# A change to a kernel

A Trainium2 kernel in raw Bass. Each change is traced through the code before it is run; then its result is given, and at the end why.

## The inputs

The reference program's inputs, by name, type and shape:

~~~text
L0_attn_x: float32 [4, 512, 128]
L0_attn_W_in: float32 [128, 128]
L0_attn_b_in: float32 [128]
L0_attn_log_A: float32 [128]
L0_attn_B_vec: float32 [128]
L0_attn_C: float32 [128, 128]
L0_attn_D: float32 [128]
L0_ffn_w_gate: float32 [352, 128]
L0_ffn_w_up: float32 [352, 128]
L0_ffn_w_down: float32 [128, 352]
L1_attn_Wq: float32 [128, 1024]
L1_attn_Wk: float32 [128, 1024]
L1_attn_Wv: float32 [128, 1024]
L1_attn_pre_proj: float32 [16, 16]
L1_attn_post_proj: float32 [16, 16]
L1_attn_mem_k: float32 [16, 16, 64]
L1_attn_mem_v: float32 [16, 16, 64]
L1_attn_Wo: float32 [1024, 128]
L1_attn_bo: float32 [128]
L1_ffn_w12: float32 [8, 256, 128]
L1_ffn_w3: float32 [8, 128, 128]
L1_ffn_shared_w1: float32 [512, 128]
L1_ffn_shared_w2: float32 [512, 128]
L1_ffn_shared_w3: float32 [128, 512]
L1_ffn_router_w: float32 [8, 128]
L1_ffn_expert_bias: float32 [8]
~~~

## The kernel

This version passes the check below. Parts that the changes do not touch are left out, as marked.

~~~python
import concourse.bass as bass
from concourse import mybir
from contextlib import ExitStack
F32 = mybir.dt.float32
I32 = mybir.dt.int32
BF16 = mybir.dt.bfloat16
ALU = mybir.AluOpType
ACT = mybir.ActivationFunctionType
AX = mybir.AxisListType
P = 128
B, T, D = 4, 512, 128
TT = T // P
FI, QB = 352, 16
FCH = [(0, 128), (128, 128), (256, 96)]
H, DH, MEM, TOPK = 16, 64, 16, 64
C = H * DH // P
HD = D + MEM
PART = P // H
PAIRS = P // PART * HD
NE, RH, SH = 8, 128, 4
UNITS = NE + SH
W = MEM + T
NT = [MEM + P * (t + 1) for t in range(TT)]
OFF = [sum(NT[:t]) for t in range(TT)]
STOT = sum(NT)
HEADS = B * H
TURNS = [(t, jt) for jt in range(TT) for t in range(jt, TT)]
DOWN = 2.0 ** -64
HIDDEN = -2.0 ** -4
LOW = -3e38
REST = 0x7FFFFFFF
TWO = 0x40000000
LEAST = 2.0 ** -126
WIN = 8
AIM = TOPK - 0.5
GAIN = 0.7
BELOW = -16.0
SAMPLE = (48, 128)
EPS = 1e-5
def mix_jobs():
    for i in range(2):
        for lo in range(0, PAIRS, 512):
            yield i, lo, min(PAIRS, lo + 512)
    yield 2, 0, 2 * D
ORDER = [(b, u) for pair in ((0, 1), (2, 3)) for us in (range(SH), range(SH, UNITS)) for b in pair for u in us]
def unit(i):
    return ORDER[i]
def last_unit(b):
    return ORDER.index((b, UNITS - 1))
def mixed_layers_kernel(nc, xT, W_in, b_in, log_A, B_vec, Cm, Dv, w_gate, w_up, w_down, WqT, WkT, WvT,
                        pre, post, memkT, memvT, Wo, bo, w12T, w3T, s1T, s2T, s3T, rwT, ebias, steer, outT):
    ctx = ExitStack()
    with ctx:
        def sb(name, shape, dt=F32):
            return ctx.enter_context(nc.sbuf_tensor(name, shape, dt))
        def pb(name, cols):
            return ctx.enter_context(nc.psum_tensor(name, [P, cols], F32))
        names = {}
        def sem(name):
            if name not in names:
                names[name] = ctx.enter_context(nc.semaphore(name))
            return names[name]
# ... lines 63 to 67 left out
        earlier = sb("earlier", [P, NE, NE])
# ... lines 69 to 89 left out
        AT, G = per_head[0][:, :, 0:D], per_head[0][:, :, D:HD]
        Bw, UmT = per_head[1][:, :, 0:D], per_head[1][:, :, D:HD]
        um_turned = sb("um_turned", [P, H, MEM])
        heads_store = [nc.dram_tensor(f"heads_store{i}", [P, H * HD], F32, kind="Internal").ap() for i in range(2)]
        mixed_store = [nc.dram_tensor(f"mixed_store{i}", [P, PAIRS], F32, kind="Internal").ap() for i in range(2)]
# ... lines 95 to 106 left out
        rstd = sb("rstd", [P, B * TT])
        hsilu = sb("hsilu", [P, 2, FI])
        qmax = sb("qmax", [P, TT * FI // QB])
        qrec = sb("qrec", [P, TT * FI // QB])
        turned = sb("turned", [P, 7, T])
        hqT = turned[:, 0:6, :].rearrange("p (a k) n -> p a k n", a=2)
        diag = turned[:, 0:B, :]
        diag3 = [turned[:, i, :] for i in (6, 0, 1, 2)]
        Y = [sb(f"Y{i}", [P, W]) for i in range(2)]
        U_st = [turned[:, 3 + i, :].rearrange("p (t d) -> p t d", t=TT) for i in range(2)]
        PT = turned[:, 0:3, :].rearrange("p i n -> p (i n)")[:, 0:P * len(TURNS)]
        mem_w = sb("mem_w", [P, TT, H, MEM])
        memT = turned[:, 5:7, :]
        Sx = [sb(f"Sx{i}", [P, TT, W]) for i in range(2)]
        Ex = [sb(f"Ex{i}", [P, TT, W]) for i in range(2)]
        h_tok = [x[:, :, :].rearrange("p t n -> p (t n)")[:, 0:TT * FI].rearrange("p (t f) -> p t f", t=TT) for x in Sx + Ex]
        work = sb("work", [P, TT, W])
        qe = work[:, :, :].rearrange("p t n -> p (t n)")[:, 0:TT * FI]
        mixed_flat = mixed[:, :]
        def tiles_of(flat):
            return [flat[:, OFF[t]:OFF[t] + NT[t]] for t in range(TT)]
        y = [tiles_of(mixed_flat[:, STOT * i:STOT * i + STOT]) for i in range(2)]
        near = tiles_of(mixed_flat[:, 2 * STOT:3 * STOT])
        steer_s = sb("steer_s", [P, 6, TT])
        size = [sb(f"size{i}", [P, TT]) for i in range(2)]
        cf = [sb(f"cf{i}", [P, 5, TT]) for i in range(2)]
        moved = sb("moved", [P, TT])
        nthr = [[sb(f"nthr{i}_{k}", [P, TT]) for k in range(2)] for i in range(2)]
        spread = sb("spread", [P, TT, P])
        above = sb("above", [P, TT])
        signs = sb("signs", [P, TT])
        least = sb("least", [P, 1])
        over = [sb(f"over{i}", [P, TT]) for i in range(2)]
        unread = [sb(f"unread{i}", [P, STOT], BF16) for i in range(3)]
        away = sb("away", [P, TT])
        away2 = sb("away2", [P, TT])
        flips = sb("flips", [P, TT], I32)
        odd2 = sb("odd2", [P, 2 * WIN])
        top = sb("top", [P, TT, WIN])
        further = sb("further", [P, TT, WIN])
        pick = sb("pick", [P, TT, 2 * WIN])
        vk_far = sb("vk_far", [P, TT])
        picked_top = sb("picked_top", [P, TT, WIN])
        vk = sb("vk", [P, TT])
        yk = sb("yk", [P, TT])
        hits = sb("hits", [1, 2 + TT], I32)
        top_all = sb("top_all", [P, 8])
        rmax = [sb(f"rmax{i}", [P, TT]) for i in range(2)]
        nmax = [sb(f"nmax{i}", [P, TT]) for i in range(2)]
        rsum = sb("rsum", [P, TT])
        rinv = [sb(f"rinv{i}", [P, TT]) for i in range(2)]
        RT = B * TT
        score = sb("score", [P, RT, NE])
        sbias = sb("sbias", [P, RT, NE])
        cmpg = Sx[0][:, :, :].rearrange("p t n -> p (t n)")[:, 0:TT * NE * NE].rearrange("p (t a c) -> p t a c", t=TT, a=NE)
        cmpe = Sx[1][:, :, :].rearrange("p t n -> p (t n)")[:, 0:TT * NE * NE].rearrange("p (t a c) -> p t a c", t=TT, a=NE)
        diag4 = [x[:, :, :].rearrange("p t n -> p (t n)")[:, TT * NE * NE + k * T:TT * NE * NE + k * T + T] for x in Sx for k in range(2)]
        rank = sb("rank", [P, TT, NE])
        gate = sb("gate", [P, TT, NE])
        gates = sb("gates", [P, RT, 3 * NE], BF16)
        gT = [x[0:3 * NE, 0:T] for x in unread]
        mo_s = Ex[0][:, 0:2, 0:T]
        mo_h = Ex[1][:, 0:2, 0:T]
        bA = pb("bA", 512)
        bBC = pb("bBC", 1024)
        bE = pb("bE", 512)
        bFGI = pb("bFGI", 1536)
        bF, bG, bI = (bFGI[:, 512 * i:512 * i + 512] for i in range(3))
        bH = pb("bH", 512)
        quad = [bA[:, :], bBC[:, 0:512], bBC[:, 512:1024], bI]
        scores_in = [bA[:, 0:NT[0]], bA[:, OFF[1]:OFF[1] + NT[1]], bBC[:, 0:NT[2]], bBC[:, 512 - MEM:1024]]
        hits_in = bA[0:1, 512 - 2 * TT * WIN:512].rearrange("p (t k) -> p t k", t=TT)
        ln4_bank = [bBC[:, 0:512], bBC[:, 512:1024], bA[:, :], bF]
        half_bank = [(bBC[:, 0:512], bI), (bA[:, :], bBC[:, 512:1024])]
        ln3_bank = [bH[:, :], bF, bG, bI]
        octo = quad + [bE[:, :], bF, bG, bH[:, :]]
        block = ctx.enter_context(nc.Block())
        mm = nc.tensor.matmul
        loads = {
            "w_small": [(win_s[:, :], W_in), (c_s[:, :], Cm), (vecs[:, 0:1], b_in), (vecs[:, 1:2], log_A),
                        (vecs[:, 2:3], B_vec), (vecs[:, 3:4], Dv), (vecs[:, 4:5], bo), (steer_s[:, :, :], steer)],
            "w_fp4": [(wg_raw[:, i, 0:2, :], w[0:256, :].rearrange("(c p) d -> p c d", p=P))
                      for i, w in enumerate((w_gate, w_up))]
                     + [(wg_raw[0:96, i, 2, :], w[256:352, :]) for i, w in enumerate((w_gate, w_up))]
                     + [(wd_raw[:, :], w_down)],
            "w_qk": [(wq_s[:, :, :], WqT), (wk_s[:, :, :], WkT), (mk_s[:, :, :], memkT)],
            "w_vo": [(wv_s[:, :, :], WvT), (wo_s[:, :, :], Wo), (mv_s[:, :, :], memvT)],
            "w_mix": [(spread_heads[i][H * k:H * k + H, H * k:H * k + H], w) for i, w in enumerate((pre, post)) for k in range(PART)],
            "w_moe": [(w12_s[:, :, :], w12T), (w3_s[:, :, :], w3T), (s1_s[:, :], s1T), (s2_s[:, :], s2T),
                      (s3_s[:, :, :], s3T), (rw_s[:, :], rwT), (eb_s[:, :], ebias.broadcast_to((P, NE)))],
        }
        LOADED = {k: 16 * len(v) for k, v in loads.items()}
        @block.sync
        def _(sp):
            for b in range(B):
                sp.dma_start(xr[:, b, :], xT[b, :, :]).then_inc(sem(f"x_loaded{b}"), 16)
            for key in ("w_small", "w_qk", "w_fp4", "w_vo", "w_mix"):
                if key == "w_mix":
                    sp.wait_ge(sem("heads_zeroed"), 1)
                for dst, src in loads[key]:
                    sp.dma_start(dst, src).then_inc(sem(key), 16)
            for i in range(2):
                sp.wait_ge(sem("heads_copied"), 6 * i + 6)
                sp.dma_start(heads_store[i], per_head[i][:, :, :].rearrange("p h n -> p (h n)")).then_inc(sem(f"heads_stored{i}"), 16)
            for i in range(2):
                sp.wait_ge(sem(f"heads_stored{i}"), 16)
                for k in range(PART):
                    rows = slice(H * k, H * k + H)
                    sp.dma_start(turned_heads[i][rows, :].rearrange("p (s n) -> p s n", n=HD),
                                 heads_store[i][rows, :].rearrange("s (h n) -> h s n", n=HD)).then_inc(sem(f"heads_turned{i}"), 16)
            for dst, src in loads["w_moe"]:
                sp.dma_start(dst, src).then_inc(sem("w_moe"), 16)
            for i in range(2):
                sp.wait_ge(sem("mix_copied"), 5 * i + 5)
                sp.dma_start(mixed_store[i], turned_heads[i]).then_inc(sem(f"mix_stored{i}"), 16)
                sp.wait_ge(sem(f"mix_stored{i}"), 16)
# ... lines 223 to 230 left out
        def _(pe):
# ... lines 232 to 264 left out
            def means(q, sequences):
                for b in sequences:
                    if q == 0:
                        pe.wait_ge(sem(f"x_loaded{b}"), 16)
                    else:
                        pe.wait_ge(sem("res_ready"), b + 1)
                    mm(quad[b], mean_w[:, :], xr[:, b, :], start=True, stop=True).then_inc(sem("ln_mean"), 1)
            def deviations(q):
                for b in range(B):
                    pe.wait_ge(sem("ln_sq"), B * q + b + 1)
                    for t in range(TT):
                        last = mm(quad[b][:, t:t + 1], sq[:, b, t * P:t * P + P], mean_w[:, 0:1], start=True, stop=True)
                    last.then_inc(sem("ln_var"), 1)
                for b in range(B):
                    pe.wait_ge(sem("ln_diag"), B * q + b + 1)
                    mm(quad[b], ones_w[:, :], diag[:, b, :], start=True, stop=True).then_inc(sem("ln_wide"), 1)
# ... lines 281 to 312 left out
            def gate_up(b, tiles):
                pe.wait_ge(sem("xqT_copied"), b + 1)
                for t in tiles:
                    i = TT * b + t
                    if i >= 2:
                        pe.wait_ge(sem("h_tok_done"), i - 1)
                    mm(quad[i % 2][:, 0:FI], sq[:, b, t * P:t * P + P], guT[:, 0, :], start=True, stop=True)
                    mm(quad[2 + i % 2][:, 0:FI], sq[:, b, t * P:t * P + P], guT[:, 1, :], start=True, stop=True).then_inc(sem("gu_done"), 1)
# ... lines 321 to 332 left out
            def mean3(b):
                pe.wait_ge(sem("res_ready"), B + b + 1)
                mm(ln3_bank[b], mean_w[:, :], xr[:, b, :], start=True, stop=True).then_inc(sem("ln_mean"), 1)
            def var3(b):
                pe.wait_ge(sem("ln_sq"), 2 * B + b + 1)
                for t in range(TT):
                    last = mm(ln3_bank[b][:, t:t + 1], sq[:, b, t * P:t * P + P], mean_w[:, 0:1], start=True, stop=True)
                last.then_inc(sem("ln_var"), 1)
            def wide3(b):
                pe.wait_ge(sem("ln_diag"), 2 * B + b + 1)
                mm(ln3_bank[b], ones_w[:, :], diag3[b], start=True, stop=True).then_inc(sem("ln_wide"), 1)
# ... lines 344 to 356 left out
            def keys(g):
                b, h = divmod(g, H)
                if g >= 4:
                    pe.wait_ge(sem("u_copied"), g - 3)
                elif g:
                    pe.wait_ge(sem("y_copied"), g)
                mm(bE[:, :], AT[:, h, :], xn[:, b, :], start=True, stop=True).then_inc(sem("y_done"), 1)
            def projected(g):
                b, h = divmod(g, H)
                pe.wait_ge(sem("y_copied"), min(g + 4, HEADS))
                for jt in range(TT):
                    done = mm(bE[:, jt * P:jt * P + P], xn[:, b, jt * P:jt * P + P], Bw[:, h, :], start=True, stop=True)
                done.then_inc(sem("projected"), 1)
            def scores(g):
                b, h = divmod(g, H)
                k = Y[g % 2]
                pe.wait_ge(sem("g_staged"), g + 1)
                pe.wait_ge(sem("y_copied"), g + 1)
                if g:
                    pe.wait_ge(sem("fetched"), TT * (g - 1) + 2)
                for t in range(TT):
                    x_t = xn[:, b, t * P:t * P + P]
                    if t == 2 and g:
                        pe.wait_ge(sem("fetched"), TT * g)
                    if t < 3:
                        last = mm(scores_in[t], x_t, k[:, 0:NT[t]], start=True, stop=True)
                    else:
                        mm(scores_in[3][:, 0:MEM], x_t, k[:, 0:MEM], start=True, stop=True).then_inc(sem("s_done"), 1)
                        last = mm(scores_in[3][:, MEM:W], x_t, k[:, MEM:W], start=True, stop=True)
                    if t in (1, 3):
                        last.then_inc(sem("s_done"), 1)
            def turn_weights(g):
                pe.wait_ge(sem("spread_ready"), g + 1)
                for k, (t, jt) in enumerate(TURNS):
                    a = MEM + jt * P
                    last = mm(bFGI[:, k * P:k * P + P], Ex[g % 2][:, t, a:a + P], spread[:, t, :], start=True, stop=True)
                last.then_inc(sem("turned_all"), 1)
            def values(g):
                b, h = divmod(g, H)
                u = U_st[g % 2]
                pe.wait_ge(sem("u_copied"), g + 1)
# ... lines 398 to 406 left out
            def found(g):
                pe.wait_ge(sem("pick_ready"), g + 1)
                mm(hits_in, ones_w[:, 0:1], pick[:, :, :], start=True, stop=True).then_inc(sem("hits_ready"), 1)
            def turn_memory(b):
                pe.wait_ge(sem("mem_ready"), H * (b + 1))
                pe.wait_ge(sem("pt_copied"), H * (b + 1))
                for i in range(2):
                    for t in range(TT):
                        last = nc.tensor.transpose(bFGI[:, i * T + t * P:i * T + t * P + P], mem_w[:, t, 8 * i:8 * i + 8, :], ident[:, :])
                last.then_inc(sem("memT_done"), 1)
            def memory_values(b):
                pe.wait_ge(sem("memT_copied"), b + 1)
                for i in range(2):
                    last = mm(bH[:, :], Um[:, i, :], memT[:, i, :], start=False, stop=i == 1)
                last.then_inc(sem("att_done"), 1)
# ... lines 422 to 450 left out
            def mean4(b):
                pe.wait_ge(sem("sum_taken"), b + 1)
                mm(ln4_bank[b], mean_w[:, :], xr[:, b, :], start=True, stop=True).then_inc(sem("ln_mean"), 1)
            def var4(b):
                pe.wait_ge(sem("ln_sq"), 3 * B + b + 1)
                for t in range(TT):
                    last = mm(ln4_bank[b][:, t:t + 1], sq[:, b, t * P:t * P + P], mean_w[:, 0:1], start=True, stop=True)
                last.then_inc(sem("ln_var"), 1)
            def wide4(b):
                pe.wait_ge(sem("ln_diag"), 3 * B + b + 1)
                mm(ln4_bank[b], ones_w[:, :], diag4[b], start=True, stop=True).then_inc(sem("ln_wide"), 1)
            def route(b):
                pe.wait_ge(sem("ln_out"), 3 * B + b + 1)
                for t in range(TT):
                    last = mm(bE[:, (TT * b + t) * NE:(TT * b + t + 1) * NE], xn[:, b, t * P:t * P + P], rw_s[:, :], start=True, stop=True)
                last.then_inc(sem("route_done"), 1)
            def turn_gates(b):
                pe.wait_ge(sem("gates_ready"), b + 1)
                if b % 2:
                    pe.wait_ge(sem("gT_copied"), b)
                for t in range(TT):
                    last = mm(octo[4][0:3 * NE, t * P:t * P + P], gates[:, TT * b + t, :], ident_h[:, :], start=True, stop=True)
                last.then_inc(sem("gT_done"), 1)
            def up(i):
                b, u = unit(i)
                pe.wait_ge(sem("ln_out"), 3 * B + max(b + 1, min(2 * i + 1, 3)))
                if i >= 2:
                    pe.wait_ge(sem("mo_ready"), i - 1)
                if u >= SH:
                    e = u - SH
                    if e == 0:
                        pe.wait_ge(sem("gT_copied"), 2 * (b // 2) + 2)
                    w1, w2 = w12_s[:, e, 0:RH], w12_s[:, e, RH:2 * RH]
                    mm(octo[4 + i % 2], onehot[:, e, :], gT[b % 2][:, :], start=True, stop=True)
                else:
                    w1, w2 = s1_s[:, u * P:u * P + P], s2_s[:, u * P:u * P + P]
                mm(half_bank[i % 2][0], w1, xn[:, b, :], start=True, stop=True)
                mm(half_bank[i % 2][1], w2, xn[:, b, :], start=True, stop=True).then_inc(sem("mo_up"), 1)
            def down4(i):
                b, u = unit(i)
                if u == 0 and b >= 2:
                    pe.wait_ge(sem("out_ready"), b - 1)
                pe.wait_ge(sem("mo_ready"), i + 1)
                w = s3_s[:, u, :] if u < SH else w3_s[:, u - SH, :]
                last = mm(octo[6 + b % 2], w, mo_h[:, i % 2, :], start=u == 0, stop=u == UNITS - 1)
                last.then_inc(sem("mo_down"), 1)
            for g in range(-2, HEADS + 1):
                if g == 1:
                    pe.wait_ge(sem("ln_out"), 3 * B)
                if 0 <= g - 1:
                    turn_weights(g - 1)
                if g == HEADS:
                    wide4(0)
                    wide4(1)
                    pe.wait_ge(sem("hits_read"), HEADS)
                    mean4(2)
                if 0 <= g < HEADS:
                    found(g)
                    projected(g)
                if 0 <= g - 1:
                    values(g - 1)
                if g and g % H == 0:
                    turn_memory(g // H - 1)
                if 0 <= g + 3 < HEADS:
                    scores(g + 3)
                if g + 4 < HEADS:
                    keys(g + 4)
                if g == -2:
                    mean3(3)
                if g == -1:
                    for b in range(1, B):
                        var3(b)
                    for b in range(1, B):
                        wide3(b)
                if g == HEADS:
                    var4(2)
                    up(0)
                if g and g % H == 0:
                    memory_values(g // H - 1)
                if g == HEADS - 2:
                    pe.wait_ge(sem("fetched"), TT * HEADS)
                    mean4(0)
                    mean4(1)
                if g == HEADS - 1:
                    var4(0)
                    var4(1)
            wide4(2)
            mean4(3)
            for i in range(B * UNITS):
                b, u = unit(i)
                if b % 2 and u == SH - 1:
                    turn_gates(b)
                if i + 1 < B * UNITS:
                    up(i + 1)
                if b % 2 and u == SH - 2:
                    turn_gates(b - 1)
                down4(i)
                if i == 0:
# ... lines 549 to 556 left out
        def _(act):
            cp = ACT.Copy
            jobs = enumerate(mix_jobs())
            def head_copies(i):
                for k in range(2):
                    for half in range(2):
                        act.wait_ge(sem(f"heads_done{half}"), 3 * i + k + 1)
                        nc.scalar.activation(per_head[i][:, 8 * k + half:8 * k + 8:2, 0:D], octo[4 + 2 * half + k].rearrange("p (h d) -> p h d", h=4), cp).then_inc(sem("heads_copied"), 1)
                for half in range(2):
                    act.wait_ge(sem(f"heads_done{half}"), 3 * i + 3)
                    nc.scalar.activation(per_head[i][:, half:H:2, D:HD], octo[4 + 2 * half][:, 0:C * MEM].rearrange("p (h m) -> p h m", h=C), cp).then_inc(sem("heads_copied"), 1)
# ... lines 568 to 578 left out
            def squares(q, sequences):
                for b in sequences:
                    act.wait_ge(sem("ln_xc"), B * q + b + 1)
                    nc.scalar.activation(sq[:, b, :], xc[:, b, :], ACT.Square).then_inc(sem("ln_sq"), 1)
# ... lines 583 to 614 left out
            def silus(b, tiles):
                for i in (TT * b + t for t in tiles):
                    act.wait_ge(sem("gu_done"), i + 1)
                    nc.scalar.activation(hsilu[:, i % 2, :], quad[i % 2][:, 0:FI], ACT.Silu).then_inc(sem("hsilu_ready"), 1)
# ... lines 619 to 625 left out
            def hidden_copies(b):
                banks = (bE, bF, bG) if b < B - 1 else (bF, bG, bI)
                for k, (o, n) in enumerate(FCH):
                    act.wait_ge(sem("hqT_done"), 3 * b + k + 1)
                    nc.scalar.activation(hqT[0:n, b % 2, k, :], banks[k][0:n, :], cp).then_inc(sem("hqT_copied"), 1)
            def key_copy(g):
                act.wait_ge(sem("y_done"), g + 1)
                if g >= 2:
                    act.wait_ge(sem("s_done"), 3 * (g - 1))
                nc.scalar.activation(Y[g % 2][:, MEM:W], bE[:, :], cp).then_inc(sem("y_copied"), 1)
            def first_tally(g):
                act.wait_ge(sem("fetched"), TT * (g + 1))
                act.wait_ge(sem("thr0_ready"), g + 1)
                for t in range(2, TT):
                    last = nc.scalar.activation(unread[1][:, OFF[t]:OFF[t] + NT[t]], Sx[g % 2][:, t, 0:NT[t]], ACT.Sign, bias=cf[g % 2][:, 0, t:t + 1],
                                                accum_out=above[:, t:t + 1])
                last.then_inc(sem("tallied0_last"), 1)
            def tally(g):
                act.wait_ge(sem("nthr1_ready"), g + 1)
                for t in range(TT):
                    last = nc.scalar.activation(unread[0][:, OFF[t]:OFF[t] + NT[t]], Sx[g % 2][:, t, 0:NT[t]], ACT.Sign, bias=nthr[g % 2][0][:, t:t + 1],
                                                accum_out=signs[:, t:t + 1])
                last.then_inc(sem("tallied"), 1)
            def count(g):
                for t in (3, 2, 1, 0):
                    act.wait_ge(sem("y_ready"), TT * g + 4 - t)
                    last = nc.scalar.activation(unread[2][:, OFF[t]:OFF[t] + NT[t]], y[g % 2][t], ACT.Sign, bias=least[:, :],
                                                accum_out=over[g % 2][:, t:t + 1])
                last.then_inc(sem("counted"), 1)
            def weigh(g):
                if g >= 2:
                    act.wait_ge(sem("turned_all"), g - 1)
                    act.wait_ge(sem("mem_ready"), g - 1)
                act.wait_ge(sem("nmax_ready"), g + 1)
                for t in range(TT):
                    nc.scalar.activation(Ex[g % 2][:, t, 0:NT[t]], Sx[g % 2][:, t, 0:NT[t]], ACT.Exp,
                                         bias=nmax[g % 2][:, t:t + 1], scale=1 / DOWN).then_inc(sem("exp_done"), 1)
            def turned_copy(g):
                act.wait_ge(sem("turned_all"), g + 1)
                if g:
                    act.wait_ge(sem("pv_done"), g)
                nc.scalar.activation(PT, bFGI[:, 0:P * len(TURNS)], cp).then_inc(sem("pt_copied"), 1)
            def value_copy(g):
                act.wait_ge(sem("projected"), g + 1)
                if g >= 2:
                    act.wait_ge(sem("pv_done"), g - 1)
                nc.scalar.activation(U_st[g % 2], bE[:, :].rearrange("p (t d) -> p t d", t=TT), cp).then_inc(sem("u_copied"), 1)
            def memory_copies(b):
                act.wait_ge(sem("memT_done"), b + 1)
                nc.scalar.activation(memT, bFGI[:, 0:2 * T].rearrange("p (i n) -> p i n", i=2), cp).then_inc(sem("memT_copied"), 1)
# ... lines 676 to 692 left out
            def roots(first, end):
                act.wait_ge(sem("ln_inv"), 3 * B + end)
                rows = rstd[:, TT * first:TT * end]
                nc.scalar.activation(rows, rows, ACT.Sqrt).then_inc(sem("ln_root"), 1)
# ... lines 697 to 746 left out
        def _(dve):
            V = nc.vector
            def quant_parts(view, n):
                g = n // QB
                rows = view.shape[0]
                return view.rearrange("p (g k) -> p g k", k=QB), qmax[0:rows, 0:g], qrec[0:rows, 0:g], qe[0:rows, 0:n], (rows, g, QB)
            def quant_scale(view, n):
                blocks, mx, rc, e, whole = quant_parts(view, n)
                V.tensor_reduce(mx, blocks, AX.X, ALU.max, apply_absolute_value=True)
                dve.drain()
                V.tensor_scalar(mx, mx, 1.0 / 6.0, 1e-12, ALU.mult, ALU.max)
                dve.drain()
                V.reciprocal(rc, mx)
                dve.drain()
                V.tensor_scalar(rc, rc, 1.0 - 2.0 ** -23, None, ALU.mult)
                dve.drain()
                V.tensor_tensor(blocks, blocks, rc.unsqueeze(2).broadcast_to(whole), ALU.mult)
                dve.drain()
            def quant_step(view, n):
                blocks, mx, rc, e, whole = quant_parts(view, n)
                V.tensor_scalar(e.bitcast(I32), view.bitcast(I32), 0x7F800000, None, ALU.bitwise_and)
                dve.drain()
                V.tensor_scalar(e, e, 1.0, 1.5 * 2.0 ** 22, ALU.max, ALU.mult)
                dve.drain()
            def quant_round(view, n):
                blocks, mx, rc, e, whole = quant_parts(view, n)
                V.tensor_tensor(view, view, e, ALU.add)
                dve.drain()
                V.tensor_tensor(view, view, e, ALU.subtract)
                dve.drain()
                return V.tensor_tensor(blocks, blocks, mx.unsqueeze(2).broadcast_to(whole), ALU.mult)
            def quantise(view, n):
                quant_scale(view, n)
                quant_step(view, n)
                return quant_round(view, n)
# ... lines 782 to 786 left out
            def centre(q, sequences):
                for b in sequences:
                    dve.wait_ge(sem("ln_mean"), B * q + b + 1)
                    V.tensor_tensor(xc[:, b, :], xr[:, b, :], quad[b], ALU.subtract).then_inc(sem("ln_xc"), 1)
            def deviation(q, b, bank):
                r = rstd[:, TT * b:TT * b + TT]
                dve.wait_ge(sem("ln_var"), B * q + b + 1)
                V.tensor_scalar(r, bank[:, 0:TT], EPS, None, ALU.add)
                dve.drain()
                V.reciprocal(r, r).then_inc(sem("ln_inv"), 1)
            def normed(q, b, bank):
                dve.wait_ge(sem("ln_wide"), B * q + b + 1)
                V.tensor_tensor(xn[:, b, :], xc[:, b, :], bank, ALU.mult).then_inc(sem("ln_out"), 1)
            def scale(q):
                for b in range(B):
                    deviation(q, b, quad[b])
                for b in range(B):
                    normed(q, b, quad[b])
# ... lines 805 to 813 left out
            for b in range(B):
                dve.wait_ge(sem("scan_in_ready"), b + 1)
                V.tensor_tensor_scan(xc[:, b, :], decay[:, :], sq[:, b, :], 0.0, ALU.mult, ALU.add).then_inc(sem("scan_done"), 1)
                V.scalar_tensor_tensor(xr[:, b, :], xn[:, b, :], vecs[:, 3:4], xr[:, b, :], ALU.mult, ALU.add)
            dve.drain()
            for b in range(B):
                dve.wait_ge(sem("y_ssm"), b + 1)
                V.tensor_tensor(xr[:, b, :], xr[:, b, :], octo[4 + b % 3], ALU.add).then_inc(sem("res_ready"), 1)
            def quantise_rows(i):
                quantise(wg_raw[:, i, 0:2, :].rearrange("p c d -> p (c d)"), 2 * D)
                dve.drain()
            def quantise_rest(i):
                quantise(wg_raw[0:96, i, 2, :], D)
                dve.drain()
# ... lines 828 to 839 left out
            def centre4(b):
                dve.wait_ge(sem("ln_mean"), 3 * B + b + 1)
                V.tensor_tensor(xc[:, b, :], xr[:, b, :], ln4_bank[b], ALU.subtract).then_inc(sem("ln_xc"), 1)
            def hidden(b, tiles):
                for t in tiles:
                    i = TT * b + t
                    dve.wait_ge(sem("hsilu_ready"), i + 1)
                    V.tensor_tensor(h_tok[b][:, t, :], hsilu[:, i % 2, :], quad[2 + i % 2][:, 0:FI], ALU.mult).then_inc(sem("h_tok_done"), 1)
# ... lines 848 to 857 left out
            def down_add(b):
                dve.wait_ge(sem("down_done"), b + 1)
                V.tensor_tensor(xr[:, b, :], xr[:, b, :], (bE if b < B - 1 else bH)[:, :], ALU.add).then_inc(sem("res_ready"), 1)
            def centre3(b):
                dve.wait_ge(sem("ln_mean"), 2 * B + b + 1)
                V.tensor_tensor(xc[:, b, :], xr[:, b, :], ln3_bank[b], ALU.subtract).then_inc(sem("ln_xc"), 1)
            for b in range(B):
                h_all, n_all = h_tok[b].rearrange("p t f -> p (t f)"), TT * FI
                dve.drain()
                quant_scale(h_all, n_all)
                if b < B - 1:
                    hidden(b + 1, (0, 1))
                if b == 2:
                    centre3(0)
                if b == B - 1:
                    normed(2, 0, ln3_bank[0])
                quant_step(h_all, n_all)
                if b < B - 1:
                    hidden(b + 1, (2, 3))
                if b:
                    down_add(b - 1)
                if b == 2:
                    deviation(2, 0, ln3_bank[0])
                quant_round(h_all, n_all).then_inc(sem("hq_ready"), 1)
            dve.wait_ge(sem("w_moe"), LOADED["w_moe"])
            dve.wait_ge(sem("masks_ready"), 1)
            def free_for_fetch(g):
                if g >= 2:
                    dve.wait_ge(sem("exp_done"), TT * (g - 1))
                    dve.wait_ge(sem("counted"), g - 1)
            def fetch(g, tiles):
                for t in tiles:
                    if t != 1:
                        dve.wait_ge(sem("s_done"), 3 * g + (1, 0, 2, 3)[t])
                    V.tensor_tensor_reduce(out=Sx[g % 2][:, t, 0:NT[t]], in0=scores_in[t], in1=causal[:, W - NT[t]:W], scale=DOWN, scalar=LOW,
                                           op0=ALU.add, op1=ALU.max, accum_out=rmax[g % 2][:, t:t + 1]).then_inc(sem("fetched"), 1)
            def measure_first(g):
                dve.wait_ge(sem("fetched"), TT * g + 1)
                V.tensor_reduce(size[g % 2][:, 0:1], Sx[g % 2][:, 0, MEM:MEM + SAMPLE[0]], AX.X, ALU.add, apply_absolute_value=True)
            def measure_others(g):
                dve.wait_ge(sem("fetched"), TT * g + 4)
                V.tensor_reduce(size[g % 2][:, 1:TT], Sx[g % 2][:, 1:TT, MEM:MEM + SAMPLE[1]], AX.X, ALU.add,
                                apply_absolute_value=True).then_inc(sem("sized"), 1)
            def tally(g):
                dve.wait_ge(sem("thr0_ready"), g + 1)
                for t in range(2):
                    last = V.tensor_scalar(unread[1][:, OFF[t]:OFF[t] + NT[t]], Sx[g % 2][:, t, 0:NT[t]], cf[g % 2][:, 0, t:t + 1], 0.0, ALU.is_ge, ALU.add,
                                           accum_out=above[:, t:t + 1])
                last.then_inc(sem("tallied0"), 1)
            def flip(g):
                dve.wait_ge(sem("counted"), g + 1)
                V.tensor_tensor(away[:, :], over[g % 2][:, :], steer_s[:, 5, :], ALU.add).then_inc(sem("away_ready"), 1)
                dve.wait_ge(sem("away_ready"), g + 1)
                V.tensor_scalar(flips[:, :], away[:, :].bitcast(I32), REST, TWO, ALU.bitwise_or, ALU.bitwise_xor).then_inc(sem("flips_ready"), 1)
                dve.wait_ge(sem("flips_ready"), g + 1)
                for t in (3, 2, 1, 0):
                    dve.wait_ge(sem("y_ready"), TT * g + 4 - t)
                    V.tensor_scalar(near[t].bitcast(I32), y[g % 2][t].bitcast(I32), flips[:, t:t + 1], None, ALU.bitwise_xor).then_inc(sem("flipped"), 1)
            def nearest(g, tiles):
                for t in tiles:
                    dve.wait_ge(sem("flipped"), TT * g + 4 - t)
                    last = V.max(top[:, t, :], near[t])
                last.then_inc(sem("topped"), 1)
            def read_hits(g):
                dve.wait_ge(sem("hits_ready"), g + 1)
                with nc.allow_low_precision(reason="whole numbers up to 512"):
                    V.tensor_reduce(hits[:, TT:TT + 1], hits_in[:, :, 0:WIN], AX.XY, ALU.add).then_inc(sem("hits_added"), 1)
                    V.tensor_reduce(hits[:, 0:TT], hits_in, AX.X, ALU.add).then_inc(sem("hits_read"), 1)
            def redo_missed(g):
                dve.wait_ge(sem("hits_added"), g + 1)
                dve.wait_ge(sem("hits_read"), g + 1)
                with dve.If(dve.value_load(hits[0:1, TT:TT + 1]) < TT * P):
                    for t in range(TT):
                        V.match_replace(near[t], top[:, t, :], near[t], LOW)
                    with nc.allow_low_precision(reason="whole numbers up to 512"):
                        V.tensor_reduce(hits[:, TT + 1:TT + 2], hits[:, 0:TT], AX.X, ALU.add)
                    dve.drain()
                    for t in range(TT):
                        V.max(further[:, t, :], near[t])
                    dve.drain()
                    V.tensor_tensor(further[:, :, :], pick[:, :, WIN:2 * WIN], further[:, :, :], ALU.mult)
                    dve.drain()
                    V.tensor_reduce(vk_far[:, :], further[:, :, :], AX.X, ALU.add)
                    dve.drain()
                    V.tensor_tensor(vk[:, :], vk[:, :], vk_far[:, :], ALU.add)
                    dve.drain()
                    V.tensor_tensor(yk[:, :].bitcast(I32), vk[:, :].bitcast(I32), flips[:, :], ALU.bitwise_xor)
                    dve.drain()
                    with dve.If(dve.value_load(hits[0:1, TT + 1:TT + 2]) < TT * P):
                        for t in range(TT):
                            V.tensor_copy(near[t], y[g % 2][t])
                        dve.drain()
                        per_tile = [dve.value_load(hits[0:1, t:t + 1]) for t in range(TT)]
                        with dve.Fori(0, TOPK // WIN):
                            for t in range(TT):
                                with dve.If(per_tile[t] < P):
                                    V.max(top_all[:, :], near[t])
                                    dve.drain()
                                    V.tensor_copy(yk[:, t:t + 1], top_all[:, WIN - 1:WIN])
                                    V.match_replace(near[t], top_all[:, :], near[t], LOW)
                                    dve.drain()
            def keep(g):
                for t in range(TT):
                    dve.wait_ge(sem("exp_done"), TT * g + t + 1)
                    V.scalar_tensor_tensor(Ex[g % 2][:, t, 0:NT[t]], y[g % 2][t], yk[:, t:t + 1], Ex[g % 2][:, t, 0:NT[t]],
                                           ALU.is_ge, ALU.mult, accum_out=rsum[:, t:t + 1]).then_inc(sem("kept"), 1)
                dve.wait_ge(sem("kept"), TT * (g + 1))
                V.reciprocal(rinv[g % 2][:, :], rsum[:, :]).then_inc(sem("p_ready"), 1)
            def take_sum(b):
                dve.wait_ge(sem("att_done"), b + 1)
                V.scalar_tensor_tensor(xr[:, b, :], bH[:, :], vecs[:, 4:5], xr[:, b, :], ALU.add, ALU.add).then_inc(sem("sum_taken"), 1)
            def pick_tops(g):
                dve.wait_ge(sem("topped"), 2 * g + 2)
                V.tensor_tensor(picked_top[:, :, :], pick[:, :, 0:WIN], top[:, :, :], ALU.mult).then_inc(sem("top_picked"), 1)
            def add_tops(g):
                dve.wait_ge(sem("top_picked"), g + 1)
                V.tensor_reduce(vk[:, :], picked_top[:, :, :], AX.X, ALU.add).then_inc(sem("vk_ready"), 1)
            def last_kept(g):
                dve.wait_ge(sem("vk_ready"), g + 1)
                V.tensor_tensor(yk[:, :].bitcast(I32), vk[:, :].bitcast(I32), flips[:, :], ALU.bitwise_xor).then_inc(sem("yk_ready"), 1)
            for g in range(-2, HEADS):
                there, coming = 0 <= g, g + 2 < HEADS
                if there:
                    flip(g)
                    nearest(g, (3, 2))
                    nearest(g, (1, 0))
                    if g == 0:
                        for b in range(1, B):
                            normed(2, b, ln3_bank[b])
                    if g > H and g % H == 1:
                        take_sum(g // H - 1)
                    read_hits(g)
                if coming:
                    free_for_fetch(g + 2)
                    fetch(g + 2, (0,))
                if there:
                    pick_tops(g)
                if coming:
                    fetch(g + 2, (1,))
                if there:
                    add_tops(g)
                if coming:
                    fetch(g + 2, (2,))
                if there:
                    last_kept(g)
                if coming:
                    measure_first(g + 2)
                    fetch(g + 2, (3,))
                if there:
                    dve.wait_ge(sem("yk_ready"), g + 1)
                    redo_missed(g)
                if coming:
                    measure_others(g + 2)
                if g == -1:
                    centre3(B - 1)
                    for b in range(1, B):
                        deviation(2, b, ln3_bank[b])
                if there:
                    dve.wait_ge(sem("yk_ready"), g + 1)
                    keep(g)
                if coming:
                    tally(g + 2)
                if g == -2:
                    down_add(B - 1)
                    centre3(1)
                    centre3(2)
                if g == HEADS - 2:
                    centre4(0)
                    centre4(1)
                if g == HEADS - 1:
                    deviation(3, 0, ln4_bank[0])
                    deviation(3, 1, ln4_bank[1])
            def route(b):
                rows = slice(TT * b, TT * b + TT)
                V.tensor_tensor(sbias[:, rows, :], score[:, rows, :], eb_s[:, :].unsqueeze(1).broadcast_to((P, TT, NE)), ALU.add)
                dve.drain()
                other = sbias[:, rows, :].unsqueeze(2).broadcast_to((P, TT, NE, NE))
                mine = sbias[:, rows, :].unsqueeze(3).broadcast_to((P, TT, NE, NE))
                V.tensor_tensor(cmpg, other, mine, ALU.is_gt)
                V.tensor_tensor(cmpe, other, mine, ALU.is_equal)
                dve.drain()
                V.tensor_tensor(cmpe, cmpe, earlier[:, :, :].unsqueeze(1).broadcast_to((P, TT, NE, NE)), ALU.mult)
                dve.drain()
                V.tensor_tensor(cmpg, cmpg, cmpe, ALU.add)
                dve.drain()
                V.tensor_reduce(rank[:, :, :], cmpg, AX.X, ALU.add)
            def weigh_experts(b):
                rows = slice(TT * b, TT * b + TT)
                V.scalar_tensor_tensor(gate[:, :, :], rank[:, :, :], 2.0, score[:, rows, :], ALU.is_lt, ALU.mult)
                dve.drain()
# ... lines 1048 to 1055 left out
            def add_out(b):
                dve.wait_ge(sem("mo_down"), last_unit(b) + 1)
                V.tensor_tensor(xc[:, b, :], xr[:, b, :], octo[6 + b % 2], ALU.add).then_inc(sem("out_ready"), 1)
            def weigh_half(i):
                b, u = unit(i)
# ... lines 1061 to 1094 left out
        def _(pool):
# ... lines 1096 to 1119 left out
            def stage_memory_keys(g):
                if g >= 2:
                    pool.wait_ge(sem("s_done"), 3 * (g - 1))
                Gp.tensor_copy(Y[g % 2][:, 0:MEM], G[:, g % H, :]).then_inc(sem("g_staged"), 1)
            def first_threshold(g):
                ph = g % 2
                pool.wait_ge(sem("sized"), g + 1)
                if g >= 2:
                    pool.wait_ge(sem("counted"), g - 1)
                Gp.tensor_tensor(cf[ph][:, :, :], size[ph][:, :].unsqueeze(1).broadcast_to((P, 5, TT)), steer_s[:, 0:5, :],
                                 ALU.mult).then_inc(sem("thr0_ready"), 1)
                Gp.tensor_scalar(nmax[ph][:, :], rmax[ph][:, :], -1 / DOWN, None, ALU.mult).then_inc(sem("nmax_ready"), 1)
            def second_threshold(g):
                ph = g % 2
                pool.wait_ge(sem("tallied0"), g + 1)
                pool.wait_ge(sem("tallied0_last"), g + 1)
                Gp.tensor_tensor(moved[:, :], above[:, :], cf[ph][:, 2, :], ALU.mult)
                pool.drain()
                Gp.tensor_tensor(nthr[ph][0][:, :], moved[:, :], cf[ph][:, 1, :], ALU.add).then_inc(sem("nthr1_ready"), 1)
                pool.drain()
                Gp.tensor_tensor(cf[ph][:, 4, :], nthr[ph][0][:, :], cf[ph][:, 4, :], ALU.add)
            def third_threshold(g):
                ph = g % 2
                pool.wait_ge(sem("tallied"), g + 1)
                Gp.tensor_tensor(moved[:, :], signs[:, :], cf[ph][:, 3, :], ALU.mult)
                pool.drain()
                Gp.tensor_tensor(nthr[ph][1][:, :], moved[:, :], cf[ph][:, 4, :], ALU.add)
                pool.drain().then_inc(sem("nthr2_ready"), 1)
            def shift(g):
                ph = g % 2
                if g >= 2:
                    pool.wait_ge(sem("kept"), TT * (g - 1))
                for t in (3, 2, 1, 0):
                    Gp.tensor_tensor(y[ph][t], Sx[ph][:, t, 0:NT[t]], nthr[ph][1][:, t:t + 1].broadcast_to((P, NT[t])), ALU.add).then_inc(sem("y_ready"), 1)
            def pick_last(g):
                pool.wait_ge(sem("away_ready"), g + 1)
                Gp.tensor_tensor(away2[:, :], away[:, :], away[:, :], ALU.mult)
                pool.drain()
                Gp.tensor_tensor(pick[:, :, :], odd2[:, :].unsqueeze(1).broadcast_to((P, TT, 2 * WIN)),
                                 away2[:, :].unsqueeze(2).broadcast_to((P, TT, 2 * WIN)), ALU.subtract)
                pool.drain()
                Gp.tensor_scalar(pick[:, :, :], pick[:, :, :], 0.0, None, ALU.is_equal).then_inc(sem("pick_ready"), 1)
            def spread_scale(g):
                b, h = divmod(g, H)
                r = rinv[g % 2]
                pool.wait_ge(sem("p_ready"), g + 1)
                if g:
                    pool.wait_ge(sem("turned_all"), g)
                Gp.tensor_tensor(spread[:, :, :], ident[:, :].unsqueeze(1).broadcast_to((P, TT, P)),
                                 r[:, :].unsqueeze(2).broadcast_to((P, TT, P)), ALU.mult).then_inc(sem("spread_ready"), 1)
                if h == 0 and b:
                    pool.wait_ge(sem("memT_done"), b)
                Gp.tensor_tensor(mem_w[:, :, h, :], Ex[g % 2][:, :, 0:MEM], r[:, :].unsqueeze(2).broadcast_to((P, TT, MEM)), ALU.mult).then_inc(sem("mem_ready"), 1)
            for g in range(-3, HEADS):
                if 0 <= g + 1 < HEADS:
                    second_threshold(g + 1)
                if g >= 0:
                    pick_last(g)
                if g + 3 < HEADS:
                    stage_memory_keys(g + 3)
                if 0 <= g + 1 < HEADS:
                    third_threshold(g + 1)
                    shift(g + 1)
                if 0 <= g + 2 < HEADS:
                    first_threshold(g + 2)
                if g == -1:
                    pool.wait_ge(sem("ln_root"), 1)
                    for b in range(1, B):
                        Gp.tensor_tensor(diag3[b].rearrange("p (t n) -> p t n", t=TT), ident[:, :].unsqueeze(1).broadcast_to((P, TT, P)),
                                         rstd[:, TT * b:TT * b + TT].unsqueeze(2).broadcast_to((P, TT, P)), ALU.mult).then_inc(sem("ln_diag"), 1)
                if g >= 0:
                    spread_scale(g)
            for b in range(B):
                pool.wait_ge(sem("ln_root"), max(b, 1) + 1)
                Gp.tensor_tensor(diag4[b].rearrange("p (t n) -> p t n", t=TT), ident[:, :].unsqueeze(1).broadcast_to((P, TT, P)),
                                 rstd[:, TT * b:TT * b + TT].unsqueeze(2).broadcast_to((P, TT, P)), ALU.mult).then_inc(sem("ln_diag"), 1)
def steering():
    from math import erfc, exp, pi, sqrt
    import numpy as np
    out = np.zeros((P, 6, TT), np.float32)
    for t in range(TT):
        for p in range(P):
            n = MEM + P * t + p + 1
            sigma = sqrt(pi / 2) / SAMPLE[min(t, 1)]
            out[p, 5, t] = NT[t] - 2 * min(n, TOPK) + 1
            if n <= TOPK:
                hidden = -HIDDEN * (SAMPLE[0] - 1 - p)
                out[p, 1, t] = -HIDDEN / 2 / hidden if hidden else -BELOW * sigma
                out[p, 0, t] = -out[p, 1, t]
                continue
            lo, hi = -8.0, 8.0
            for _ in range(60):
                z = (lo + hi) / 2
                lo, hi = (z, hi) if n * erfc(z / sqrt(2)) / 2 > AIM else (lo, z)
            slope = n * exp(-z * z / 2) / sqrt(2 * pi)
            step = sigma / slope
            half = GAIN * step / 2
            if t < 2:
                out[p, 0:3, t] = z * sigma, AIM * step - z * sigma, -step
            else:
                out[p, 0:3, t] = -z * sigma, (AIM - NT[t] / 2) * step - z * sigma, -step / 2
            out[p, 3:5, t] = -half, half * (2 * AIM - NT[t])
    return out
def kernel(**inputs):
    import numpy as np
    import concourse.bacc as bacc
    from concourse.bass_utils import run_bass_kernel_spmd
    a = {k: np.asarray(v) for k, v in inputs.items()}
    def col(x):
        return x.reshape(-1, 1)
    def chunked(w):
        return w.reshape(-1, P, w.shape[1]).transpose(1, 0, 2)
    def mem(m):
        return m.transpose(0, 2, 1).reshape(C, P, MEM).transpose(1, 0, 2)
    arrays = {
        "xT": a["L0_attn_x"].transpose(0, 2, 1), "W_in": a["L0_attn_W_in"], "b_in": col(a["L0_attn_b_in"]),
# ... lines 1236 to 1247 left out
    for name, v in arrays.items():
        v = np.ascontiguousarray(v)
        feeds[f"in_{name}"] = v
        args.append(nc.dram_tensor(f"in_{name}", v.shape, mybir.dt.from_np(v.dtype), kind="ExternalInput").ap())
    args.append(nc.dram_tensor("outT", (B, D, T), F32, kind="ExternalOutput").ap())
# ... lines 1253 to 1256 left out
~~~

## The check

Each version is built for the chip and then run in the instruction-level simulator with its race detector on. The run must end, and the outputs must be finite and agree with the reference within bounds. A version can fail by a data race, a semaphore race, a deadlock, NaN or inf, wrong values, a read of memory that it has not written, or a refusal by the build. The simulator fills memory that was never written with NaN and refuses most reads of bytes that still belong to an earlier tile.

## Change 1, to the kernel above

~~~diff
--- before.py
+++ after.py
@@ -147,7 +147,6 @@
         pick = sb("pick", [P, TT, 2 * WIN])
         vk_far = sb("vk_far", [P, TT])
         picked_top = sb("picked_top", [P, TT, WIN])
-        vk = sb("vk", [P, TT])
         yk = sb("yk", [P, TT])
         hits = sb("hits", [1, 2 + TT], I32)
         top_all = sb("top_all", [P, 8])
@@ -176,6 +175,8 @@
         quad = [bA[:, :], bBC[:, 0:512], bBC[:, 512:1024], bI]
         scores_in = [bA[:, 0:NT[0]], bA[:, OFF[1]:OFF[1] + NT[1]], bBC[:, 0:NT[2]], bBC[:, 512 - MEM:1024]]
         hits_in = bA[0:1, 512 - 2 * TT * WIN:512].rearrange("p (t k) -> p t k", t=TT)
+        steer_p = bA[:, OFF[2]:OFF[2] + TT]
+        vk = bA[:, OFF[2] + TT:OFF[2] + 2 * TT]
         ln4_bank = [bBC[:, 0:512], bBC[:, 512:1024], bA[:, :], bF]
         half_bank = [(bBC[:, 0:512], bI), (bA[:, :], bBC[:, 512:1024])]
         ln3_bank = [bH[:, :], bF, bG, bI]
@@ -502,7 +503,7 @@
                 if g == HEADS:
                     wide4(0)
                     wide4(1)
-                    pe.wait_ge(sem("hits_read"), HEADS)
+                    pe.wait_ge(sem("yk_ready"), HEADS)
                     mean4(2)
                 if 0 <= g < HEADS:
                     found(g)
@@ -906,7 +907,7 @@
                 last.then_inc(sem("tallied0"), 1)
             def flip(g):
                 dve.wait_ge(sem("counted"), g + 1)
-                V.tensor_tensor(away[:, :], over[g % 2][:, :], steer_s[:, 5, :], ALU.add).then_inc(sem("away_ready"), 1)
+                V.tensor_tensor(away[:, :], over[g % 2][:, :], steer_p, ALU.add).then_inc(sem("away_ready"), 1)
                 dve.wait_ge(sem("away_ready"), g + 1)
                 V.tensor_scalar(flips[:, :], away[:, :].bitcast(I32), REST, TWO, ALU.bitwise_or, ALU.bitwise_xor).then_inc(sem("flips_ready"), 1)
                 dve.wait_ge(sem("flips_ready"), g + 1)
@@ -939,9 +940,9 @@
                     dve.drain()
                     V.tensor_reduce(vk_far[:, :], further[:, :, :], AX.X, ALU.add)
                     dve.drain()
-                    V.tensor_tensor(vk[:, :], vk[:, :], vk_far[:, :], ALU.add)
+                    V.tensor_tensor(vk, vk, vk_far[:, :], ALU.add)
                     dve.drain()
-                    V.tensor_tensor(yk[:, :].bitcast(I32), vk[:, :].bitcast(I32), flips[:, :], ALU.bitwise_xor)
+                    V.tensor_tensor(yk[:, :].bitcast(I32), vk.bitcast(I32), flips[:, :], ALU.bitwise_xor)
                     dve.drain()
                     with dve.If(dve.value_load(hits[0:1, TT + 1:TT + 2]) < TT * P):
                         for t in range(TT):
@@ -967,16 +968,20 @@
                 dve.wait_ge(sem("att_done"), b + 1)
                 V.scalar_tensor_tensor(xr[:, b, :], bH[:, :], vecs[:, 4:5], xr[:, b, :], ALU.add, ALU.add).then_inc(sem("sum_taken"), 1)
             def pick_tops(g):
+                dve.wait_ge(sem("pick_ready"), g + 1)
                 dve.wait_ge(sem("topped"), 2 * g + 2)
                 V.tensor_tensor(picked_top[:, :, :], pick[:, :, 0:WIN], top[:, :, :], ALU.mult).then_inc(sem("top_picked"), 1)
             def add_tops(g):
                 dve.wait_ge(sem("top_picked"), g + 1)
-                V.tensor_reduce(vk[:, :], picked_top[:, :, :], AX.X, ALU.add).then_inc(sem("vk_ready"), 1)
+                V.tensor_reduce(vk, picked_top[:, :, :], AX.X, ALU.add).then_inc(sem("vk_ready"), 1)
             def last_kept(g):
                 dve.wait_ge(sem("vk_ready"), g + 1)
-                V.tensor_tensor(yk[:, :].bitcast(I32), vk[:, :].bitcast(I32), flips[:, :], ALU.bitwise_xor).then_inc(sem("yk_ready"), 1)
+                V.tensor_tensor(yk[:, :].bitcast(I32), vk.bitcast(I32), flips[:, :], ALU.bitwise_xor).then_inc(sem("yk_ready"), 1)
             for g in range(-2, HEADS):
                 there, coming = 0 <= g, g + 2 < HEADS
+                if g == 0:
+                    V.tensor_copy(steer_p, steer_s[:, 5, :]).then_inc(sem("steer_moved"), 1)
+                    dve.wait_ge(sem("steer_moved"), 1)
                 if there:
                     flip(g)
                     nearest(g, (3, 2))
@@ -987,20 +992,18 @@
                     if g > H and g % H == 1:
                         take_sum(g // H - 1)
                     read_hits(g)
+                    pick_tops(g)
                 if coming:
                     free_for_fetch(g + 2)
                     fetch(g + 2, (0,))
                 if there:
-                    pick_tops(g)
+                    add_tops(g)
                 if coming:
                     fetch(g + 2, (1,))
                 if there:
-                    add_tops(g)
+                    last_kept(g)
                 if coming:
                     fetch(g + 2, (2,))
-                if there:
-                    last_kept(g)
-                if coming:
                     measure_first(g + 2)
                     fetch(g + 2, (3,))
                 if there:
@@ -1167,12 +1170,17 @@
                     pool.wait_ge(sem("turned_all"), g)
                 Gp.tensor_tensor(spread[:, :, :], ident[:, :].unsqueeze(1).broadcast_to((P, TT, P)),
                                  r[:, :].unsqueeze(2).broadcast_to((P, TT, P)), ALU.mult).then_inc(sem("spread_ready"), 1)
+            def weigh_memory(g):
+                b, h = divmod(g, H)
+                r = rinv[g % 2]
                 if h == 0 and b:
                     pool.wait_ge(sem("memT_done"), b)
                 Gp.tensor_tensor(mem_w[:, :, h, :], Ex[g % 2][:, :, 0:MEM], r[:, :].unsqueeze(2).broadcast_to((P, TT, MEM)), ALU.mult).then_inc(sem("mem_ready"), 1)
             for g in range(-3, HEADS):
                 if 0 <= g + 1 < HEADS:
                     second_threshold(g + 1)
+                if g >= 1:
+                    weigh_memory(g - 1)
                 if g >= 0:
                     pick_last(g)
                 if g + 3 < HEADS:
@@ -1189,6 +1197,7 @@
                                          rstd[:, TT * b:TT * b + TT].unsqueeze(2).broadcast_to((P, TT, P)), ALU.mult).then_inc(sem("ln_diag"), 1)
                 if g >= 0:
                     spread_scale(g)
+            weigh_memory(HEADS - 1)
             for b in range(B):
                 pool.wait_ge(sem("ln_root"), max(b, 1) + 1)
                 Gp.tensor_tensor(diag4[b].rearrange("p (t n) -> p t n", t=TT), ident[:, :].unsqueeze(1).broadcast_to((P, TT, P)),
~~~

### Trace

1. The diff in order:
   - `vk` leaves SBUF.
   - `steer_p = bA[:, OFF[2]:OFF[2] + TT]` and `vk = bA[:, OFF[2] + TT:...]` are new columns of PSUM tensor `bA`.
   - `mean4(2)` now waits on `yk_ready` instead of `hits_read`.
   - `flip` reads `steer_p`.
   - `redo_missed`, `add_tops` and `last_kept` use the PSUM `vk`.
   - `pick_tops` gains a `pick_ready` wait.
   - A copy into `steer_p` at g == 0 increments `steer_moved`.
   - `pick_tops`, `add_tops` and `last_kept` each move one fetch earlier.
   - The `mem_w` multiply is split into `weigh_memory(g-1)`, placed in the next Pool trip, with a tail call.

2. Column map. NT = 144, 272, 400, 528 and OFF = 0, 144, 416, 816. Bank `bA` holds scores 0 in 0:144, scores 1 in 144:416, `steer_p` in 416:420, `vk` in 420:424, and `hits_in` in 448:512. No bytes overlap, and 512 fp32 is one 2 KiB bank.

3. Do the matmuls with `start=True` in `bA` destroy `vk` or `steer_p`? The Trainium skill's PSUM page says that such a matmul clears only the bits of the bank, and bytes it does not write keep their data. The stored values therefore survive `scores` and `found`.

4. Operand rules. `flip` has `over` in SBUF and `steer_p` in PSUM. `last_kept` has `vk` in PSUM and `flips` in SBUF. The `redo_missed` add has one PSUM input and a 4-byte PSUM output. Each has at most one PSUM tensor input and runs on the Vector engine. Both names are already APs, so dropping `[:, :]` is consistent.

5. First write of `steer_p`, at DVE g = 0. Could PE be in `scores(2)` then? PE trip -1 issues `scores(2)`, then `var3(1..3)` with `ln_var`. DVE trip -1 ends with `deviation(2, b, ...)`, which waits for `ln_var`. Matmuls complete in program order, so `scores(2)` is done. `scores(3)` waits for `fetched` >= 4*2+2 = 10, which comes in DVE trip 0 after the copy. `found(0)` needs `pick_ready` >= 1, behind `away_ready`. The copy is ordered, and `steer_moved` orders it before `flip(0)`.

6. The bank needs ordering as a whole. The same skill page says that a PE write and a VectorE read or write in one bank and quadrant collide even at disjoint columns. Every DVE touch of `bA` therefore has to be ordered against every PE write of it. `vk` spans all 128 partitions, as do the scores, so all four quadrants are shared.

7. `pick_tops(g)` touches SBUF only. Its new wait is already implied: `read_hits(g)` waited for `hits_ready`, and `found(g)` issues after `pick_ready`. No hang arises from it.

8. `add_tops(g)` writes `vk` between `fetch(g+2, (0,))` and `fetch(g+2, (1,))`. The next PE write of `bA` is `scores(g+3)`, gated by `pe.wait_ge(sem("fetched"), TT * (g - 1) + 2)` with argument g+3, that is `fetched` >= 4(g+2)+2. That count needs tile 1 of g+2. The write itself is followed on DVE by `last_kept`'s wait for `vk_ready`, but that comes after tile 1. `found(g)` has already finished. PE's gate is the completion of the following DVE instruction, which comes after `add_tops` in the FIFO.

9. Is `last_kept(g)` also before that gate? The new order is `fetch(g + 2, (1,))`, then `last_kept(g)`, then `fetch(g + 2, (2,))`. For g = 0, `fetch(2, (0,))` makes `fetched` 9 and `fetch(2, (1,))` makes it 10. `scores(3)` waits for exactly 10, then writes `bA[:, 0:144]` and `bA[:, 144:416]`. At that moment DVE starts `last_kept(0)`, which reads `bA[:, 420:424]`. In between it waits only for `vk_ready` >= 1, an increment of its own. It increments `yk_ready`, on which PE waits only at g == HEADS.

10. Could another PE wait hold `scores(3)` until `yk_ready`? In PE trip 0:
    - `found(0)` and `projected(0)` need `pick_ready` 1 and `y_copied` 4.
    - `values(-1)` is skipped.
    - `scores(3)` needs `g_staged` 4, `y_copied` 4 and `fetched` 10.
    - The memory-key staging for g = 3 waits for `s_done` 6, which means `scores(1)`. It precedes the third threshold in Pool trip 0.
    - `key_copy(3)` waits for `y_done` 4 and `s_done` 6.

    None of these names `yk_ready`, `kept` or `p_ready` of trip 0. The ACT loop order and the middle of `values` are left out, but the printed waits give no edge from `last_kept(0)` to `scores(3)`.

11. A middle trip, g = 20: `fetched` reaches 4*22+2 = 90 after tile 1, and `scores(23)` waits for 90. `turn_weights(19)` needs `spread_ready` 20, which comes from `keep(19)` and is already past. `last_kept(20)` again runs beside PE writes of `bA`. `redo_missed(20)`, when its `If` is taken, reads and writes `vk` there too. At g = 62 and 63 no `scores(g+3)` exists, so the last trips escape.

12. `flip(g+1)` reads `steer_p` after `keep(g)`, while `scores(g+3)` from PE trip g may still be running. DVE's wait for its `s_done` is in `fetch(g+3, (0,))`, after the flip. `counted` comes from ACT on older scores, so no printed line closes this either; hidden ACT order might.

13. `mean4(2)` overwrites `bA` after `yk_ready` 64. Could `redo_missed(63)` still use `vk`? PE runs `turn_weights(63)` first, which waits for `spread_ready` 64, behind `p_ready` 64 and so behind `keep(63)`. This closes.

14. `weigh_memory(g-1)` reads `Ex` and `rinv` one trip later. `weigh(g+1)` waits for `mem_ready` >= g, so `Ex` is safe. `keep(g+1)` waits for `exp_done` of g+1, so `rinv` is safe. It now comes after `second_threshold(g+1)`, which needs `first_tally(g+1)`. A cycle arises only if ACT issues `weigh(g+1)` before that tally, and those lines are left out. For g-1 = 16 the wait `memT_done` >= 1 is met in PE trip 16.

15. Ranking. The unordered pair `last_kept(g)` against `scores(g+3)` in bank `bA` is present from g = 0 and recurs through g = 60. The flip read is a second instance, and the Pool order is only a possibility in unseen lines. The forecast is a PSUM bank conflict, reported as a data race.

Verdict before the run: it fails with a data race (chance of passing: 13 in 100).

### Result

The version failed with a data race.

~~~text
PsumBankConflict: PSUM bank conflict (core 0): PE WRITE(bA) and the earlier DVE READ(bA) both use PSUM bank 0, partitions 0-31, and nothing orders them: the earlier instruction is DVE instruction #276 and engine PE is only synchronized with DVE instructions through #275.
Prior Instruction I-6279 : DVE TensorTensor wait:S[vk_ready]>=1 out=[dt.int32@yk_set:[[4, 128], [1, 4]]] in=[dt.int32@bA_set+420:[[512, 128], [1, 4]], dt.int32@flips_set:[[4, 128], [1, 4]]] op=AluOpType.bitwise_xor  update:S[yk_ready]++1
Current Instruction I-603 :  PE Matmult wait:S[fetched]>=10 out=[dt.float32@bA_set:[[512, 128], [1, 144]]] in=[dt.float32@Y1_set:[[528, 128], [1, 144]], dt.float32@xn_set:[[2048, 128], [1, 128]]] start_tensor_calc=True stop_tensor_calc=True tile_size=(128, 128) tile_position=(0, 0) 
~~~

## Trying a fix

Steps 9 and 10 found it: DVE #276 is `last_kept(0)` at `bA` column 420, #275 is tile 1, and PE's `fetched` >= 10 covers only #275. The read must precede tile 1. Steps 11 and 12 name its siblings: `redo_missed` can use SBUF `yk`; `flip` needs `s_done`.

~~~diff
--- before.py
+++ after.py
@@ -907,4 +907,6 @@
                 last.then_inc(sem("tallied0"), 1)
             def flip(g):
+                if g + 2 < HEADS:
+                    dve.wait_ge(sem("s_done"), 3 * (g + 2) + 1)
                 dve.wait_ge(sem("counted"), g + 1)
                 V.tensor_tensor(away[:, :], over[g % 2][:, :], steer_p, ALU.add).then_inc(sem("away_ready"), 1)
@@ -941,7 +943,9 @@
                     V.tensor_reduce(vk_far[:, :], further[:, :, :], AX.X, ALU.add)
                     dve.drain()
-                    V.tensor_tensor(vk, vk, vk_far[:, :], ALU.add)
+                    V.tensor_tensor(yk[:, :].bitcast(I32), yk[:, :].bitcast(I32), flips[:, :], ALU.bitwise_xor)
                     dve.drain()
-                    V.tensor_tensor(yk[:, :].bitcast(I32), vk.bitcast(I32), flips[:, :], ALU.bitwise_xor)
+                    V.tensor_tensor(yk[:, :], yk[:, :], vk_far[:, :], ALU.add)
+                    dve.drain()
+                    V.tensor_tensor(yk[:, :].bitcast(I32), yk[:, :].bitcast(I32), flips[:, :], ALU.bitwise_xor)
                     dve.drain()
                     with dve.If(dve.value_load(hits[0:1, TT + 1:TT + 2]) < TT * P):
@@ -999,9 +1003,7 @@
                 if there:
                     add_tops(g)
+                    last_kept(g)
                 if coming:
                     fetch(g + 2, (1,))
-                if there:
-                    last_kept(g)
-                if coming:
                     fetch(g + 2, (2,))
                     measure_first(g + 2)
~~~

`add_tops` and `last_kept` now both precede the tile-1 fetch that releases `scores(g+3)`. The repeated xor recovers the same `vk` bits from `yk` in SBUF. `flip(g)` waits for count 3(g+2)+1, posted after both `bA` matmuls of `scores(g+2)`; these need nothing from `flip(g)`, since `found(g)` comes later on PE. The left-out ACT order, with the moved `mem_ready`, remains the main risk of a deadlock. Chance of passing: 85 in 100.

The patched version passed the check.

The pass confirms that the three hunks together order what the check saw and that no deadlock arises. It does not show whether `redo_missed` took its `If`, and no chip ran it. "covers only #275" is loose: by the message PE is synchronized with every DVE instruction through #275, not with #275 alone. "need nothing from `flip(g)`" guesses at left-out ACT lines. The patch cures the fault, giving up the overlap of a tile-1 fetch between `add_tops` and `last_kept`.

## Why change 1 failed

The deciding rule is the Trainium skill's PSUM page: a TensorE write and a VectorE read in one bank and quadrant collide even at disjoint columns. In the kernel before the change `vk` and the operand of `flip` were SBUF tensors, so these lines shared no bank with the matmuls.

A chip could be harmed too whenever the two accesses overlap in time: the collision raises an error status and can give wrong read data. Not run.

The trace in hindsight. The forecast was right, and step 9 decided it. One detail of step 5 is false: DVE trip -1 does not end with `deviation(2, b, ...)`, since `tally(1)` follows it. The copy into `steer_p` still comes later in DVE order than the wait for `ln_var`, so the step's conclusion stands. Step 11 names g = 62 and 63 as the trips without a `scores(g+3)`; g = 61 has none either, which agrees with the g = 60 of step 15. Step 11's `redo_missed` access and step 12's `flip` read are likely further instances of the conflict; the message reports neither, and the patched version has neither. Steps 10, 12 and 14 left room for left-out ACT order. The message settles step 10, since no edge orders the pair. Step 14's possible Pool cycle is settled by the patched version, which leaves `weigh_memory` where the change put it and ran to its end.

To carry over. When a small operand moves into spare columns of a PSUM bank that matmuls write, check each of its reads and writes on both sides: against the semaphore that shows the earlier matmuls into that bank done, and against the count that releases the next one. Free columns in a shared quadrant do not separate the engines, so an access placed after the releasing increment is unordered unless another wait orders it.
